# A change to a kernel

A Trainium2 kernel in raw Bass. Each change is traced through the code before it is run; then its result is given, and at the end why.

## The inputs

From the reference program:

~~~python
kernel_name = 'mk_decoder_postln_d1_seqx_r8_c7ff98'
~~~

The reference program's inputs, by name, type and shape:

~~~text
x: float32 [16, 64, 128]
ctx_1024: float32 [16, 64, 128]
L0_attn_W_in_o: float32 [128, 512]
L0_attn_b_in_o: float32 [512]
L0_attn_W_out_o: float32 [256, 128]
L0_attn_b_out_o: float32 [128]
L0_attn_W_in_i: float32 [256, 512]
L0_attn_conv_w: float32 [256, 4]
L0_attn_conv_b: float32 [256]
L0_attn_W_xp: float32 [256, 160]
L0_attn_W_dt: float32 [128, 256]
L0_attn_b_dt: float32 [256]
L0_attn_A_log: float32 [256, 16]
L0_attn_D_skip: float32 [256]
L0_attn_W_out_i: float32 [256, 256]
L0_xattn_Wq_w: float32 [128, 128]
L0_xattn_Wq_b: float32 [128]
L0_xattn_Wk_w: float32 [128, 128]
L0_xattn_Wk_b: float32 [128]
L0_xattn_Wv_w: float32 [128, 128]
L0_xattn_Wv_b: float32 [128]
L0_xattn_Wo_w: float32 [128, 128]
L0_xattn_Wo_b: float32 [128]
L0_ffn_w1_w: float32 [512, 128]
L0_ffn_w1_s: float32 [512]
L0_ffn_w2_w: float32 [512, 128]
L0_ffn_w2_s: float32 [512]
L0_ffn_h1_w: float32 [512, 512]
L0_ffn_h1_s: float32 [512]
L0_ffn_h2_w: float32 [512, 512]
L0_ffn_h2_s: float32 [512]
L0_ffn_w3_w: float32 [128, 512]
L0_ffn_w3_s: float32 [128]
~~~

## The kernel

This version passes the check below. Parts that the changes do not touch are left out, as marked.

~~~python
from contextlib import ExitStack
import concourse.bass as bass
from concourse import mybir
import numpy as np
ALU = mybir.AluOpType
AX = mybir.AxisListType
ACT = mybir.ActivationFunctionType
F32 = mybir.dt.float32
BF16 = mybir.dt.bfloat16
P = 128
BATCH, SEQ = 16, 64
TOKENS = BATCH * SEQ
BLOCKS = 4
T = TOKENS // BLOCKS
SEQS = T // SEQ
PAIRS = SEQS // 2
TILES = T // P
INNER = 256
CH = INNER // P
# ... lines 20 to 22 left out
GROUP = 4
GROUPS = STEPS // GROUP
TAPS = 4
HEADS, DK = 16, 8
# ... lines 27 to 32 stand in the diff
DA_RING = 2
CHUNK = 2
B_RING, C_RING = 2, 2
RING = 4
WARM_UP = 18
KEEP = 2
MATS = [("win_xT", CH * P), ("win_i", CH * 2 * INNER), ("cwT", INNER), ("wxpT", INNER), ("wdt", INNER), ("wbc", CH * BC),
        ("win_z", INNER), ("ident", P), ("mean", P), ("centre", P), ("ones", P), ("headblk", P), ("headsel", HEADS),
# ... lines 41 to 48 stand in the diff
    for name, w in parts:
        at[name] = (n, n + w)
        n += w
    return at, n
MAT_AT, MAT_COLS = columns(MATS)
VEC_AT, VEC_COLS = columns(VECS)
LOADS = [("win_xT", "win_i"), ("cwT", "wbc"), ("win_z", "headsel"), ("wkT", "wvT"), ("wouto", "w3"), ("wouti", "wqT"), ("w1T", "h2T")]
LANES = {
    "front": (("xm",), ("delta",), ("bc",), ("soft",), ("soft_end",)),
    "gates": (("gate_m",), ("gate_z",)),
    "kv": (("keys",), ("key_norm",), ("values",)),
# ... lines 60 to 67 stand in the diff
    "pe": """
# ... lines 69 to 113 stand in the diff
        scan_out:4 scan_in:6 soft_end:1 scan_in:7 scan_in:8 scan_out:5 scan_out:6 scan_in:9 scan_out:7 scan_in:10
        scan_out:8 scan_in:11 scan_in:12 scan_out:9 scan_out:10 scan_out:11 scan_in:13 scan_in:14 scan_in:15
        soft_end:2 scan_out:12 scan_out:13 scan_out:14 scan_out:15 query:0 scan_in:16 scan_in:17 scan_in:18
        scan_out:16 scan_in:19 scan_in:20 scan_out:17 scan_out:18 scan_out:19 scan_in:21 scan_out:20 scan_in:22
# ... lines 118 to 133 left out
def filled_in(step):
    kind, *at = step
    if kind == "attend":
# ... lines 137 to 145 stand in the diff
            "centre_w": [("wc",), ("w3c",)], "centre_b": [("bias",)]}.get(kind, [])
def emptied_in(step, engine):
    kind, *at = step
    if engine == "act":
        if kind == "attend":
            return [("s", at[0], 2 * at[1]), ("s", at[0], 2 * at[1] + 1)]
        one = {"xm": "xm", "gate_m": "zm", "gate_z": "z", "keys": "k", "norm_scale": "var", "query": "q", "query_norm": "ssq",
               "hid1": "h1", "hid2": "h2"}
        if kind in one:
            return [(one[kind], *at)]
        return {"prep": [("wfz",)], "prep2": [("wxd",)], "centre_w": [("wc",), ("w3c",)]}.get(kind, [])
    if kind == "attend_out":
# ... lines 158 to 168 stand in the diff
    emptied, emptier = {}, {}
    for engine in ("act", "dve"):
        keys_of = [key for step in steps[engine] for key in emptied_in(step, engine)]
        emptied.update((key, n + 1) for n, key in enumerate(keys_of))
        emptier.update((key, engine) for key in keys_of)
    with ExitStack() as ctx:
        def sb(name, shape, dt=F32):
            return ctx.enter_context(nc.sbuf_tensor(name, [P, *shape], dt))
        def psum(name, shape):
            return ctx.enter_context(nc.psum_tensor(name, [P, *shape], F32))
        def sem(name):
            return ctx.enter_context(nc.semaphore(name))
        mat = sb("mat", [MAT_COLS])
        vec = sb("vec", [VEC_COLS])
        cw_row = sb("cw_row", [TAPS, INNER])
        bv_row = sb("bv_row", [P])
        s3_centre = sb("s3_centre", [P])
        x = sb("x", [TOKENS])
        kv = sb("kv", [TOKENS])
# ... lines 188 to 197 left out
        xc, zgate, mgate, delta, du = ([sb(f"{n}{b}", [CH, T]) for b in range(KEEP)]
# ... lines 199 to 204 left out
        prod = [sb(f"prod{i}", [GROUP + i, CH, T, SG]) for i in range(GROUPS)]
        keysT = [sb(f"keys{b}", [T]) for b in range(KEEP)]
        vmask = [sb(f"vmask{b}", [PAIRS, HG, VROW]) for b in range(KEEP)]
        ssk, rk = (sb(n, [TILES, HEADS]) for n in ("ssk", "rk"))
# ... lines 209 to 220 stand in the diff
        x2 = [sb(f"x2_{i}", [T]) for i in range(2)]
        final = [sb(f"final{i}", [T]) for i in range(2)]
        def m(name):
            return mat[:, MAT_AT[name][0]:MAT_AT[name][1]]
        def v(name):
            return vec[:, VEC_AT[name][0]:VEC_AT[name][1]]
        ident, mean, ones = m("ident"), m("mean"), m("ones")
        spent = [mat[:, 0:512], mat[:, 512:1024], cw_row[:, 0:2, :].rearrange("p k c -> p (k c)"), cw_row[:, 2:4, :].rearrange("p k c -> p (k c)")]
# ... lines 229 to 235 stand in the diff
        no_decay = sem("no_decay_at_starts")
        small = sem("small_ready")
        a_exp = sem("a_exp_ready")
        bias_ready = sem("conv_bias_ready")
        soft_rest = sem("softplus_rest_step")
        log_one_ready = sem("log_one_ready")
        soft_act = sem("softplus_act_step")
        soft_dve = sem("softplus_dve_step")
        soft_step = sem("softplus_step")
        bc_stored = sem("bc_stored")
        b_loaded = [sem(f"b_loaded{i}") for i in range(B_RING)]
        c_loaded = [sem(f"c_loaded{i}") for i in range(C_RING)]
        decay_ready = sem("decay_ready")
        in_ready = sem("scan_input_ready")
        scanned = sem("scanned")
        product = sem("output_product")
        reduced = sem("reduced")
        skip_ready = sem("skip_ready")
        y_ready = sem("gated_y_ready")
        rk_ready = sem("rk_ready")
# ... lines 256 to 262 stand in the diff
        stored = [sem(f"stored{i}") for i in range(2)]
        block = ctx.enter_context(nc.Block())
        def tile(key):
            return bank[number[key] % WORK_BANKS]
        def wait_emptied(eng, key):
            eng.wait_ge(used[emptier[key]], emptied[key])
        def wait_filled(eng, key):
            eng.wait_ge(filled, number[key] + 1)
        def wait_bank_free(eng, key):
            n = number[key]
            if n >= WORK_BANKS:
                wait_emptied(eng, work[n - WORK_BANKS])
# ... lines 275 to 291 left out
        def mask_queries(eng, engine, b):
# ... lines 293 to 295 left out
            engine.tensor_tensor(qmask[:, :, :], q[:, None, :].broadcast_to([P, HI, T]), v("hmask")[:, :, None].broadcast_to([P, HI, T]),
                                 ALU.mult).then_inc(qm_ready, 1)
        @block.sync
        def _(sp):
            def load(name, dst, src):
                sp.dma_start(dst, src).then_inc(loaded[name], 16)
# ... lines 302 to 304 left out
            def prep():
                load_mats(0)
                load("vec", vec[:, :], vecs)
                load("cw", cw_row[:, :, :].rearrange("p k c -> p (k c)"), cw.broadcast_to([P, TAPS * INNER]))
                load("x", x[:, :], xT)
                for n in range(1, 3):
# ... lines 311 to 316 stand in the diff
                wait_emptied(sp, ("bc", b))
                sp.dma_start(scratch[b, :, :], bc_row[0:BC, :]).then_inc(bc_stored, 16)
            def fetch(b, first):
                rows = scratch[b, first:first + CHUNK * SG, :].rearrange("n t -> (n t)")
                return rows.unsqueeze(0).broadcast_to([P, CHUNK * SG * T])
            def b_fetch(c):
                b, n = divmod(c * CHUNK, STEPS)
                sp.wait_ge(bc_stored, 16 * (b + 1))
                if c >= B_RING:
                    sp.wait_ge(in_ready, CHUNK * (c - B_RING + 1))
                sp.dma_start(b_buf[c % B_RING][:, :, :].rearrange("p n t -> p (n t)"), fetch(b, SG * n)).then_inc(b_loaded[c % B_RING], 16)
            def c_fetch(c):
                b, n = divmod(c * CHUNK, STEPS)
                sp.wait_ge(bc_stored, 16 * (b + 1))
                if c >= C_RING:
                    sp.wait_ge(product, CHUNK * (c - C_RING + 1))
# ... lines 333 to 336 left out
            parts_of = {"prep": prep, "bc_store": bc_store, "b_fetch": b_fetch, "c_fetch": c_fetch, "store": store}
# ... lines 338 to 343 left out
        def _(pe):
            mm = nc.tensor.matmul
            def wait_mats(*names):
                for n in names:
                    pe.wait_ge(loaded[n], 16)
            def prep():
# ... lines 350 to 374 left out
            def prep2():
# ... lines 376 to 381 left out
            def xm(b):
# ... lines 383 to 387 left out
                for c in range(CH):
                    o = tile(("xm", b))[:, c * T:(c + 1) * T].rearrange("p (s t) -> p s t", t=SEQ)
                    for k in range(TAPS - 1, -1, -1):
                        late = TAPS - 1 - k
                        mm(o[:, :, late:], wf4[:, k, c * P:(c + 1) * P], xs[:, :, 0:SEQ - late], start=(late == 0), stop=False,
                           skip_group_check=True)
# ... lines 394 to 398 left out
            def gate_m(b):
# ... lines 400 to 405 left out
            def gate_z(b):
# ... lines 407 to 411 left out
            def delta_(b):
# ... lines 413 to 417 left out
                        i = mm(tile(("dl", b))[:, c * T:(c + 1) * T], wxd[:, k, c * P:(c + 1) * P], xc[b % KEEP][:, k, :], start=(k == 0), stop=(k == CH - 1))
                i.then_inc(filled, 1)
            def bc(b):
# ... lines 421 to 423 left out
                wait_bank_free(pe, ("bc", b))
                for k in range(CH):
                    i = mm(tile(("bc", b))[0:BC, 0:T], wbc[:, k, :], xc[b % KEEP][:, k, :], start=(k == 0), stop=(k == CH - 1))
                i.then_inc(filled, 1)
            def centre_w():
                wait_mats("win_z", "wouto")
                wait_bank_free(pe, ("wc",))
                for k in range(CH + 1):
                    w = m("wouto")[:, k * P:(k + 1) * P] if k < CH else m("wo")
# ... lines 433 to 439 stand in the diff
            def centre_b():
                wait_mats("win_z")
                wait_bank_free(pe, ("bias",))
                mm(tile(("bias",))[:, 0:2], m("centre"), v("b_out_bo"), start=True, stop=True).then_inc(filled, 1)
            def keys(b):
                wait_mats("kv", "wkT")
                wait_bank_free(pe, ("k", b))
                mm(tile(("k", b))[:, 0:T], m("wkT"), kv[:, tok(b)], start=True, stop=True).then_inc(filled, 1)
            def key_norm(b):
                wait_bank_free(pe, ("ssk", b))
                wait_emptied(pe, ("k", b))
                for t in range(TILES):
                    i = mm(tile(("ssk", b))[:, t * HEADS:(t + 1) * HEADS], k2[:, t * P:(t + 1) * P], m("headsel"), start=True, stop=True)
                i.then_inc(filled, 1)
# ... lines 454 to 463 stand in the diff
                wait_bank_free(pe, ("oi", b))
                pe.wait_ge(y_ready, b + 1)
                w = m("wouti").rearrange("p (k n) -> p k n", k=CH)
                for c in range(CH):
                    for k in range(CH):
                        i = mm(tile(("oi", b))[:, c * T:(c + 1) * T], w[:, k, c * P:(c + 1) * P], yg[:, k, :], start=(k == 0), stop=(k == CH - 1))
                i.then_inc(filled, 1)
            def proj_out(b):
                wait_bank_free(pe, ("d1", b))
                mm(tile(("d1", b))[:, 0:T], m("centre"), x[:, tok(b)], start=True, stop=False)
                wait_emptied(pe, ("oi", b))
# ... lines 475 to 477 left out
                i.then_inc(filled, 1)
            def norm_var(b, i_):
# ... lines 480 to 483 left out
            def query(b):
# ... lines 485 to 487 left out
            def query_norm(b):
# ... lines 489 to 491 left out
            def attend(b, h):
# ... lines 493 to 495 left out
                two = (2 * h, 2 * h + 1)
# ... lines 497 to 507 left out
            def attend_out(b):
# ... lines 509 to 513 left out
                for p in range(PAIRS):
                    for i_ in range(HI):
                        for g in range(HG):
                            for e in range(2):
# ... lines 518 to 521 left out
                                if (p, i_, g) == (PAIRS - 1, HI - 1, HG - 1):
                                    i.then_inc(filled, 1)
            def attn_out(b):
                wait_bank_free(pe, ("d2", b))
                mm(tile(("d2", b))[:, 0:T], ident, x1[:, :], start=True, stop=False)
                wait_emptied(pe, ("o", b, 1))
# ... lines 528 to 546 stand in the diff
                wait_bank_free(pe, ("d3", b))
# ... lines 548 to 562 stand in the diff
        @block.scalar
        def _(act):
            act_ = nc.scalar.activation
            table = [None]
# ... lines 567 to 576 left out
            def prep():
# ... lines 578 to 584 left out
            def prep2():
# ... lines 586 to 605 left out
            def gate_m(b):
# ... lines 607 to 614 left out
                i.then_inc(used["act"], 1)
            def gate_z(b):
                silu_tanh()
                if b == 0:
                    act.wait_ge(small, 1)
                if b >= KEEP:
                    wait_emptied(act, ("oi", b - KEEP))
                wait_filled(act, ("z", b))
                for c in range(CH):
                    i = act_(zgate[b % KEEP][:, c, :], tile(("z", b))[:, c * T:(c + 1) * T], ACT.Tanh, bias=half_bz[:, c:c + 1], scale=0.5)
# ... lines 625 to 630 stand in the diff
            def soft(b):
                exp_ln()
                act.wait_ge(soft_act, 3 * b + 1)
# ... lines 634 to 641 stand in the diff
                exp_ln()
                b, n = divmod(s, STEPS)
                if s == 0:
                    act.wait_ge(small, 2)
# ... lines 646 to 657 left out
            def skip(b):
# ... lines 659 to 664 left out
            def keys(b):
# ... lines 666 to 672 left out
            def norm_var(b, i):
# ... lines 674 to 682 left out
            def norm_scale(b, i):
                exp_ln()
                k, n = norm_kind(i), norm_number(b, i)
                before = {1: ("d2", b - 1), 2: ("d1", b), 3: ("d3", b - 1)}[i]
# ... lines 687 to 692 left out
            def query(b):
# ... lines 694 to 699 left out
                act_(q2[:, :], tile(("q", b))[:, 0:T], ACT.Square, bias=v("bq")).then_inc(used["act"], 1)
            def query_norm(b):
# ... lines 702 to 705 left out
                act_(rq[:, :], tile(("ssq", b))[:, 0:T], ACT.Ln, bias=v("eps")[:, 1:2]).then_inc(used["act"], 1)
                wait_emptied(act, ("ssq", b))
                act_(rq[:, :], rq[:, :], ACT.Exp, scale=-1.0).then_inc(rq_ready, 1)
            def attend(b, h):
                for g in (2 * h, 2 * h + 1):
                    if b > 0 and g == 0:
                        wait_filled(act, ("o", b - 1, 1))
                    wait_filled(act, ("s", b, g))
# ... lines 714 to 737 stand in the diff
        @block.vector
        def _(dve):
            vec_ = nc.vector
            def prep():
                starts = decay[:, :, :, :, :].rearrange("p r k c (s t) -> p (r k c s) t", t=SEQ)[:, :, 0:1]
                vec_.memset(starts, 0.0).then_inc(no_decay, 1)
                dve.wait_ge(loaded["vec"], 16)
                vec_.tensor_scalar(half_bz[:, :], v("b_z"), 0.5, None, ALU.mult).then_inc(small, 1)
                vec_.tensor_reduce(wsum[:, :], v("conv_w").rearrange("p (c k) -> p c k", c=CH), axis=AX.X, op=ALU.add).then_inc(bias_ready, 1)
                dve.wait_ge(a_exp, 1)
                vec_.tensor_scalar(neg_a[:, :], neg_a[:, :], -1.0, None, ALU.mult).then_inc(small, 1)
                dve.wait_ge(loaded["cw"], 16)
                wait_filled(dve, ("wfx",))
                vec_.tensor_tensor(wf4[:, :, :], cw_row[:, :, :], tile(("wfx",))[:, None, 0:INNER].broadcast_to([P, TAPS, INNER]),
                                   ALU.mult).then_inc(used["dve"], 1)
                wait_filled(dve, ("bf",))
                vec_.tensor_copy(bf[:, 0:CH], tile(("bf",))[:, 0:CH]).then_inc(used["dve"], 1)
                dve.wait_ge(loaded["cwT"], 16)
                wait_filled(dve, ("bfr",))
                r3 = slice(0, TAPS - 1)
                vec_.scalar_tensor_tensor(out=corr[r3, :], in0=tile(("bfr",))[r3, 0:INNER], scalar=-1.0, in1=m("cwT")[r3, :],
                                          op0=ALU.mult, op1=ALU.mult).then_inc(used["dve"], 1)
                wait_emptied(dve, ("bf",))
                dve.wait_ge(bias_ready, 1)
                vec_.tensor_tensor(wsum[:, :], wsum[:, :], bf[:, 0:CH], ALU.mult).then_inc(bias_ready, 1)
                dve.wait_ge(bias_ready, 2)
                vec_.tensor_tensor(conv_bias[:, :], wsum[:, :], v("conv_b"), ALU.add).then_inc(bias_ready, 1)
# ... lines 765 to 775 stand in the diff
            def bc(b):
                if b > 0:
                    dve.wait_ge(bc_stored, 16 * b)
                wait_filled(dve, ("bc", b))
                vec_.tensor_copy(bc_row[0:BC, :], tile(("bc", b))[0:BC, 0:T]).then_inc(used["dve"], 1)
            def delta_(b):
# ... lines 782 to 785 left out
                    i = vec_.tensor_scalar(pre[:, c, :], tile(("dl", b))[:, c * T:(c + 1) * T], v("b_dt")[:, c:c + 1], 0.0,
                                           ALU.add, ALU.max)
                i.then_inc(soft_dve, 1)
            def soft(b):
                dve.wait_ge(soft_act, 3 * b + 3)
                e = tile(("dl", b))[:, :].rearrange("p (c t) -> p c t", c=CH)
# ... lines 792 to 801 left out
            def soft_end(b):
                if b == 0:
                    soft_end_of(dve, vec_, b)
            def scan(s):
# ... lines 806 to 810 left out
            def reduce(g):
# ... lines 812 to 819 left out
                dst = part.rearrange("p (c t) -> p c t", c=CH) if last else prod[-1][:, GROUP, :, :, 0]
                vec_.tensor_reduce(dst.rearrange("p c t -> p (c t)") if last else dst, prod[n][:, :, :, :, :].rearrange("p q c t k -> p (c t) q k"),
                                   axis=AX.XY, op=ALU.add).then_inc(reduced, 1)
            def key_norm(b):
                wait_filled(dve, ("ssk", b))
                vec_.tensor_scalar(ssk[:, :, :].rearrange("p t h -> p (t h)"), tile(("ssk", b))[:, 0:TILES * HEADS], L2_EPS, None,
                                   ALU.add).then_inc(used["dve"], 1)
                wait_emptied(dve, ("ssk", b))
                vec_.reciprocal(rk[:, :, :], ssk[:, :, :]).then_inc(rk_ready, 1)
            def values(b):
# ... lines 830 to 835 left out
                for p in range(PAIRS):
                    src = tile(("v", b))[:, p * P:(p + 1) * P].rearrange("p (g i d) -> p g i d", g=HG, i=HI)
                    dst = vmask[b % KEEP][:, p, :, :].rearrange("p g (i w) -> p g i w", i=HI)[:, :, :, 0:DK]
                    scale = rk[:, p, :].rearrange("p (g i) -> p g i", g=HG)[:, :, :, None].broadcast_to([P, HG, HI, DK])
# ... lines 840 to 848 left out
            def gate_out(b):
# ... lines 850 to 854 left out
                                          in1=tile(("oi", b))[:, :].rearrange("p (c t) -> p c t", c=CH),
                                          op0=ALU.add, op1=ALU.mult).then_inc(used["dve"], 1)
            def norm_apply(b, i):
# ... lines 858 to 867 left out
                elif i == 1:
                    wait_filled(dve, ("d2", b - 1))
                elif b >= 2:
                    wait_filled(dve, ("d3", b - 2))
                dst = x1 if i == 1 else x2[b % 2]
                vec_.scalar_tensor_tensor(out=dst[:, :], in0=dev, scalar=b_centred[:, i - 1:i], in1=root[k][:, :],
                                          op0=ALU.add, op1=ALU.mult).then_inc(used["dve"], 1)
            def query(b):
                if b == BLOCKS - 1:
                    mask_queries(dve, vec_, b)
            def attend_out(b):
                dve.wait_ge(rq_ready, b + 1)
                if b > 0:
                    wait_filled(dve, ("d2", b - 1))
                for e in range(2):
                    wait_filled(dve, ("o", b, e))
                    h, r = (t[:, :].rearrange("p (a e q) -> p a e q", a=PAIRS, e=2)[:, :, e, :] for t in (heads_out, rq))
# ... lines 885 to 900 stand in the diff
            for kind, *at in steps["dve"]:
                if kind in parts_of:
                    parts_of[kind](*at)
        @block.gpsimd
        def _(pool):
# ... lines 906 to 931 left out
            def soft_end(b):
                if b > 0:
                    soft_end_of(pool, nc.gpsimd, b)
            def query(b):
                if b < BLOCKS - 1:
                    mask_queries(pool, nc.gpsimd, b)
            parts_of = {"scan_in": scan_in, "scan_out": scan_out, "soft_end": soft_end, "query": query}
# ... lines 939 to 941 left out
def kernel(**inputs):
# ... lines 943 to 947 left out
    def col(w):
        return np.reshape(w, (-1, P)).T
# ... lines 950 to 964 left out
    vectors = {
        "b_x": col(a["attn_b_in_o"][:INNER]), "b_z": col(a["attn_b_in_o"][INNER:]),
        "conv_w": rows(a["attn_conv_w"]), "conv_b": col(a["attn_conv_b"]), "b_dt": col(a["attn_b_dt"]),
# ... lines 968 to 974 stand in the diff
    arrays = {
        "xT": np.ascontiguousarray(a["x"].reshape(TOKENS, P).T),
        "ctxT": np.ascontiguousarray(a["ctx_1024"].reshape(TOKENS, P).T),
# ... lines 978 to 984 stand in the diff
    scratch = nc.dram_tensor("bc_scratch", [BLOCKS, BC, T], F32, kind="Internal").ap()
    decoder_layer(nc, *args, scratch, out)
    r = run_bass_kernel_spmd(nc, [arrays], core_ids=[0])
    return r.results[0]["outT"].T.reshape(BATCH, SEQ, P)
~~~

## The check

Each version is built for the chip and then run in the instruction-level simulator with its race detector on. The run must end, and the outputs must be finite and agree with the reference within bounds. A version can fail by a data race, a semaphore race, a deadlock, NaN or inf, wrong values, a read of memory that it has not written, or a refusal by the build. The simulator fills memory that was never written with NaN and refuses most reads of bytes that still belong to an earlier tile.

## Change 1, to the kernel above

~~~diff
--- before.py
+++ after.py
@@ -27,6 +27,7 @@
 HG, HI = 4, 4
 HID = 512
 FT = HID // P
+FP = FT // 2
 VROW = HI * (32 + DK)
 BC = 2 * STATES
 WORK_BANKS = 4
@@ -41,8 +42,7 @@
         ("wkT", P), ("wvT", P), ("wouto", CH * P), ("wo", P), ("w3", FT * P), ("wouti", CH * INNER), ("wqT", P),
         ("w1T", HID), ("w2T", HID), ("h1T", FT * HID), ("h2T", FT * HID)]
 VECS = [("b_x", CH), ("b_z", CH), ("conv_w", CH * TAPS), ("conv_b", CH), ("b_dt", CH), ("a_log", CH * STATES),
-        ("d_skip", CH), ("b_out_bo", 2), ("bq", 1), ("bk", 1), ("s1", FT), ("s2", FT), ("h1s", FT),
-        ("h2s", FT), ("s3", 1), ("hmask", HI), ("early", SEQS * (TAPS - 1)), ("eps", 2)]
+        ("d_skip", CH), ("b_out_bo", 2), ("bq", 1), ("bk", 1), ("s3", 1), ("hmask", HI), ("early", SEQS * (TAPS - 1)), ("eps", 2)]
 LN_EPS, L2_EPS = 1e-5, 1e-8
 def columns(parts):
     at, n = {}, 0
@@ -60,8 +60,7 @@
     "attn": (("skip",), ("mamba_y",), ("gate_out",), ("proj_out",), ("norm_var", 1), ("norm_scale", 1), ("norm_apply", 1),
              ("query",), ("query_norm",), ("attend", 0), ("attend", 1), ("attend_out",), ("attn_out",),
              ("norm_var", 2), ("norm_scale", 2), ("norm_apply", 2)),
-    "ffn": (("gate_up", 0), ("gate_up", 1), ("gate_up", 2), ("gate_up", 3), ("hid1", 0), ("hid1", 1), ("hid1", 2),
-            ("hid1", 3), ("hid2", 0), ("hid2", 1), ("hid2", 2), ("hid2", 3), ("down",), ("norm_var", 3),
+    "ffn": (("gate_up", 0), ("gate_up", 1), ("hid1", 0), ("hid1", 1), ("hid2", 0), ("hid2", 1), ("down",), ("norm_var", 3),
             ("norm_scale", 3), ("norm_apply", 3)),
 }
 ORDER = {
@@ -69,45 +68,39 @@
         prep xm:0 prep2 bc:0 delta:0 xm:1 gate_m:0 gate_m:1 gate_z:1 bc:1 delta:1 xm:2 gate_z:0 keys:0 bc:2
         key_norm:0 centre_w centre_b delta:2 xm:3 gate_m:2 gate_out:0 proj_out:0 norm_var:0:1 values:0 keys:1
         query:0 gate_z:2 bc:3 delta:3 query_norm:0 attend:0:0 attend:0:1 attend_out:0 gate_out:1 key_norm:1 values:1
-        attn_out:0 norm_var:0:2 keys:2 gate_up:0:0 gate_up:0:1 gate_up:0:2 gate_up:0:3 proj_out:1 norm_var:1:1
-        hid1:0:0 hid1:0:1 hid1:0:2 hid1:0:3 query:1 key_norm:2 query_norm:1 hid2:0:0 hid2:0:1 hid2:0:2 hid2:0:3
-        attend:1:0 attend:1:1 keys:3 attend_out:1 gate_out:2 attn_out:1 norm_var:1:2 down:0 norm_var:0:3 gate_up:1:0
-        gate_up:1:1 gate_up:1:2 gate_up:1:3 values:2 proj_out:2 hid1:1:0 norm_var:2:1 hid1:1:1 hid1:1:2 query:2
-        hid1:1:3 query_norm:2 hid2:1:0 hid2:1:1 hid2:1:2 attend:2:0 attend:2:1 hid2:1:3 gate_m:3 attend_out:2
-        gate_z:3 attn_out:2 gate_out:3 norm_var:2:2 down:1 norm_var:1:3 gate_up:2:0 gate_up:2:1 gate_up:2:2
-        gate_up:2:3 proj_out:3 hid1:2:0 norm_var:3:1 hid1:2:1 hid1:2:2 query:3 key_norm:3 values:3 query_norm:3
-        attend:3:0 hid1:2:3 attend:3:1 hid2:2:0 attend_out:3 hid2:2:1 hid2:2:2 attn_out:3 hid2:2:3 norm_var:3:2
-        down:2 norm_var:2:3 gate_up:3:0 gate_up:3:1 gate_up:3:2 gate_up:3:3 hid1:3:0 hid1:3:1 hid1:3:2 hid1:3:3
-        hid2:3:0 hid2:3:1 hid2:3:2 hid2:3:3 down:3 norm_var:3:3
+        attn_out:0 norm_var:0:2 keys:2 gate_up:0:0 gate_up:0:1 proj_out:1 norm_var:1:1
+        hid1:0:0 hid1:0:1 query:1 key_norm:2 query_norm:1 hid2:0:0 hid2:0:1         attend:1:0 attend:1:1 keys:3 attend_out:1 gate_out:2 attn_out:1 norm_var:1:2 down:0 norm_var:0:3 gate_up:1:0
+        gate_up:1:1 values:2 proj_out:2 hid1:1:0 norm_var:2:1 hid1:1:1 query:2
+        query_norm:2 hid2:1:0 hid2:1:1 attend:2:0 attend:2:1 gate_m:3 attend_out:2
+        gate_z:3 attn_out:2 gate_out:3 norm_var:2:2 down:1 norm_var:1:3 gate_up:2:0 gate_up:2:1         proj_out:3 hid1:2:0 norm_var:3:1 hid1:2:1 query:3 key_norm:3 values:3 query_norm:3
+        attend:3:0 attend:3:1 hid2:2:0 attend_out:3 hid2:2:1 attn_out:3 norm_var:3:2
+        down:2 norm_var:2:3 gate_up:3:0 gate_up:3:1 hid1:3:0 hid1:3:1         hid2:3:0 hid2:3:1 down:3 norm_var:3:3
     """,
     "act": """
         prep xm:0 prep2 delta:0 soft:0 skip:0 xm:1 gate_m:0 gate_m:1 decay:0 delta:1 decay:1 decay:2 decay:3 decay:4
         gate_z:1 decay:5 decay:6 soft:1 decay:7 xm:2 decay:8 keys:0 gate_z:0 decay:9 decay:10 centre_w delta:2
         decay:11 skip:1 soft:2 decay:12 decay:13 gate_m:2 norm_var:0:1 xm:3 decay:14 norm_scale:0:1 keys:1 decay:15
         decay:16 delta:3 query:0 soft:3 gate_z:2 query_norm:0 attend:0:0 attend:0:1 decay:17 decay:18 decay:19
-        norm_var:0:2 decay:20 decay:21 norm_scale:0:2 keys:2 decay:22 gate_up:0:0 gate_up:0:1 skip:2 gate_up:0:2
-        gate_up:0:3 norm_var:1:1 norm_scale:1:1 decay:23 decay:24 hid1:0:0 hid1:0:1 hid1:0:2 hid1:0:3 query:1
-        decay:25 decay:26 query_norm:1 hid2:0:0 hid2:0:1 hid2:0:2 hid2:0:3 attend:1:0 attend:1:1 keys:3 decay:27
+        norm_var:0:2 decay:20 decay:21 norm_scale:0:2 keys:2 decay:22 gate_up:0:0 gate_up:0:1 skip:2         norm_var:1:1 norm_scale:1:1 decay:23 decay:24 hid1:0:0 hid1:0:1 query:1
+        decay:25 decay:26 query_norm:1 hid2:0:0 hid2:0:1 attend:1:0 attend:1:1 keys:3 decay:27
         norm_var:1:2 decay:28 norm_scale:1:2 norm_var:0:3 decay:29 norm_scale:0:3 gate_up:1:0 gate_up:1:1
-        gate_up:1:2 gate_up:1:3 decay:30 norm_var:2:1 decay:31 norm_scale:2:1 hid1:1:0 hid1:1:1 hid1:1:2 query:2
-        skip:3 hid1:1:3 query_norm:2 hid2:1:0 hid2:1:1 hid2:1:2 attend:2:0 attend:2:1 hid2:1:3 gate_m:3 gate_z:3
-        norm_var:2:2 norm_scale:2:2 norm_var:1:3 norm_scale:1:3 gate_up:2:0 gate_up:2:1 gate_up:2:2 gate_up:2:3
-        norm_var:3:1 norm_scale:3:1 hid1:2:0 hid1:2:1 hid1:2:2 query:3 query_norm:3 attend:3:0 hid1:2:3 attend:3:1
-        hid2:2:0 hid2:2:1 hid2:2:2 norm_var:3:2 hid2:2:3 norm_scale:3:2 norm_var:2:3 norm_scale:2:3 gate_up:3:0
-        gate_up:3:1 gate_up:3:2 gate_up:3:3 hid1:3:0 hid1:3:1 hid1:3:2 hid1:3:3 hid2:3:0 hid2:3:1 hid2:3:2 hid2:3:3
-        norm_var:3:3 norm_scale:3:3
+        decay:30 norm_var:2:1 decay:31 norm_scale:2:1 hid1:1:0 hid1:1:1 query:2
+        skip:3 query_norm:2 hid2:1:0 hid2:1:1 attend:2:0 attend:2:1 gate_m:3 gate_z:3
+        norm_var:2:2 norm_scale:2:2 norm_var:1:3 norm_scale:1:3 gate_up:2:0 gate_up:2:1         norm_var:3:1 norm_scale:3:1 hid1:2:0 hid1:2:1 query:3 query_norm:3 attend:3:0 attend:3:1
+        hid2:2:0 hid2:2:1 norm_var:3:2 norm_scale:3:2 norm_var:2:3 norm_scale:2:3 gate_up:3:0
+        gate_up:3:1 hid1:3:0 hid1:3:1 hid2:3:0 hid2:3:1         norm_var:3:3 norm_scale:3:3
     """,
     "dve": """
-        prep bc:0 prep2 delta:0 soft:0 soft_end:0 scan:0 bc:1 scan:1 delta:1 scan:2 scan:3 scan:4 scan:5 soft:1
+        prep bc:0 prep2 delta:0 soft:0 soft_end:0 scan:0 bc:1 scan:1 delta:1 scan:2 fold:0 scan:3 fold:1 scan:4 fold:2 scan:5 soft:1
         scan:6 bc:2 reduce:0 key_norm:0 scan:7 centre_b scan:8 scan:9 reduce:1 delta:2 mamba_y:0 scan:10 scan:11
         gate_out:0 scan:12 soft:2 reduce:2 scan:13 norm_apply:0:1 values:0 scan:14 scan:15 bc:3 delta:3 soft:3
         reduce:3 mamba_y:1 scan:16 scan:17 attend_out:0 scan:18 gate_out:1 key_norm:1 scan:19 scan:20 values:1
-        norm_apply:0:2 gate_up:0:0 gate_up:0:1 gate_up:0:2 gate_up:0:3 scan:21 scan:22 norm_apply:1:1 scan:23
+        norm_apply:0:2 gate_up:0:0 gate_up:0:1 scan:21 scan:22 norm_apply:1:1 scan:23
         scan:24 key_norm:2 reduce:4 reduce:5 mamba_y:2 scan:25 attend_out:1 scan:26 scan:27 gate_out:2
-        norm_apply:1:2 scan:28 norm_apply:0:3 gate_up:1:0 gate_up:1:1 gate_up:1:2 scan:29 gate_up:1:3 values:2
+        norm_apply:1:2 scan:28 norm_apply:0:3 gate_up:1:0 gate_up:1:1 scan:29 values:2
         norm_apply:2:1 reduce:6 scan:30 scan:31 reduce:7 attend_out:2 mamba_y:3 gate_out:3 norm_apply:2:2
-        norm_apply:1:3 gate_up:2:0 gate_up:2:1 gate_up:2:2 gate_up:2:3 norm_apply:3:1 key_norm:3 query:3 values:3
-        attend_out:3 norm_apply:3:2 norm_apply:2:3 gate_up:3:0 gate_up:3:1 gate_up:3:2 gate_up:3:3 norm_apply:3:3
+        norm_apply:1:3 gate_up:2:0 gate_up:2:1 norm_apply:3:1 key_norm:3 query:3 values:3
+        attend_out:3 norm_apply:3:2 norm_apply:2:3 gate_up:3:0 gate_up:3:1 norm_apply:3:3
     """,
     "pool": """
         scan_in:0 scan_in:1 scan_in:2 scan_out:0 scan_out:1 scan_out:2 scan_in:3 scan_in:4 scan_in:5 scan_out:3
@@ -137,9 +130,11 @@
         return [("s", at[0], 2 * at[1]), ("s", at[0], 2 * at[1] + 1)]
     if kind == "attend_out":
         return [("o", at[0], 0), ("o", at[0], 1)]
+    if kind == "gate_up":
+        return [("g", *at), ("u", *at)]
     one = {"xm": "xm", "gate_m": "zm", "gate_z": "z", "delta": "dl", "bc": "bc", "keys": "k", "key_norm": "ssk", "values": "v",
            "gate_out": "oi", "proj_out": "d1", "norm_var": "var", "query": "q", "query_norm": "ssq",
-           "attn_out": "d2", "gate_up": "gu", "hid1": "h1", "hid2": "h2", "down": "d3"}
+           "attn_out": "d2", "hid1": "h1", "hid2": "h2", "down": "d3"}
     if kind in one:
         return [(one[kind], *at)]
     return {"prep": [("wfx",), ("bf",), ("bfr",), ("wfz",)], "prep2": [("bfm",), ("wxd",)],
@@ -158,11 +153,13 @@
         return [("o", at[0], 0), ("o", at[0], 1)]
     if kind == "norm_apply":
         return [(f"d{at[1]}", at[0])]
-    one = {"soft": "dl", "bc": "bc", "key_norm": "ssk", "values": "v", "gate_out": "oi", "gate_up": "gu"}
+    if kind == "gate_up":
+        return [("g", *at), ("u", *at)]
+    one = {"soft": "dl", "bc": "bc", "key_norm": "ssk", "values": "v", "gate_out": "oi"}
     if kind in one:
         return [(one[kind], *at)]
     return {"prep": [("wfx",), ("bf",), ("bfr",)], "prep2": [("bfm",)], "centre_b": [("bias",)]}.get(kind, [])
-def decoder_layer(nc, xT, ctxT, mats, vecs, bv, cw, scratch, out):
+def decoder_layer(nc, xT, ctxT, mats, vecs, bv, cw, srow, scratch, out):
     steps = schedule()
     work = [key for step in steps["pe"] for key in filled_in(step)]
     number = {key: n for n, key in enumerate(work)}
@@ -209,12 +206,13 @@
         b_centred = sb("b_centred", [2])
         wouto_wo_c = sb("wouto_wo_c", [CH + 1, P])
         w3_c = sb("w3_c", [FT, P])
-        pre, expo, logt, trunc, rest, gated, yg = (sb(n, [CH, T]) for n in ("pre", "expo", "logt", "trunc", "rest", "gated", "yg"))
+        pre, expo, trunc, rest, gated, yg = (sb(n, [CH, T]) for n in ("pre", "expo", "trunc", "rest", "gated", "yg"))
+        logt = expo
         hid_a, hid_b = (sb(n, [FT, T]) for n in ("hid_a", "hid_b"))
         hid_c = hid_a
+        s_row = [h.rearrange("p k t -> p (k t)")[:, n * HID:(n + 1) * HID] for h in (hid_a[:, :, :], hid_b[:, :, :]) for n in range(2)]
         qmask = sb("qmask", [HI, T])
-        up = [sb(f"up{i}", [T]) for i in range(2)]
-        half_s1, half_s12 = sb("half_s1", [FT]), sb("half_s12", [FT])
+        up = [sb(f"up{i}", [2, T]) for i in range(FP)]
         sq, root = ({k: sb(f"{n}_{k}", [T]) for k in ("attn", "ffn")} for n in ("sq", "root"))
         k2, x1, q, q2, rq, heads_out = (sb(n, [T]) for n in ("k2", "x1", "q", "q2", "rq", "heads_out"))
         part = mat[:, MAT_AT["cwT"][0]:MAT_AT["cwT"][0] + CH * T]
@@ -229,7 +227,7 @@
         attn = [a.rearrange("p (a i t) -> p a i t", a=PAIRS, i=HI) for a in spent]
         decay = psum("decay", [DA_RING, SG, CH, T])
         bank = [psum(f"work{i}", [512]) for i in range(WORK_BANKS)]
-        loaded = {n: sem(f"loaded_{n}") for n in ("vec", "x", "kv", "bv", "cw", *(a for a, _ in LOADS))}
+        loaded = {n: sem(f"loaded_{n}") for n in ("vec", "x", "kv", "bv", "cw", "srow", *(a for a, _ in LOADS))}
         filled = sem("work_filled")
         used = {"act": sem("work_used_by_act"), "dve": sem("work_used_by_dve")}
         zeroed = sem("zeroed")
@@ -256,7 +254,8 @@
         k_ready = sem("keys_ready")
         sq_ready = {k: sem(f"squares_ready_{k}") for k in ("attn", "ffn")}
         root_ready = {k: sem(f"root_ready_{k}") for k in ("attn", "ffn")}
-        up_ready, up_gated = sem("up_ready"), sem("up_gated")
+        up_ready = sem("up_ready")
+        folded = sem("scales_folded")
         q_ready = sem("q_ready")
         qm_ready = sem("qmask_ready")
         rq_ready = sem("rq_ready")
@@ -311,6 +310,9 @@
                     load_mats(n)
                 load("kv", kv[:, :], ctxT)
                 load("bv", bv_row[0:1, :], bv)
+                for n, h in enumerate((hid_a, hid_b)):
+                    two = slice(n * 2 * HID, (n + 1) * 2 * HID)
+                    sp.dma_start(h[:, :, :].rearrange("p k t -> p (k t)"), srow[:, two].broadcast_to([P, 2 * HID])).then_inc(loaded["srow"], 16)
                 for n in range(3, len(LOADS)):
                     load_mats(n)
             def bc_store(b):
@@ -433,7 +435,7 @@
                     i = mm(tile(("wc",))[:, k * P:(k + 1) * P], w, m("centre"), start=True, stop=True)
                 i.then_inc(filled, 1)
                 wait_bank_free(pe, ("w3c",))
-                pe.wait_ge(small, 4)
+                pe.wait_ge(small, 3)
                 for k in range(FT):
                     i = mm(tile(("w3c",))[:, k * P:(k + 1) * P], m("w3")[:, k * P:(k + 1) * P], s3_centre[:, :], start=True, stop=True)
                 i.then_inc(filled, 1)
@@ -454,10 +456,11 @@
             def values(b):
                 wait_mats("bv")
                 wait_bank_free(pe, ("v", b))
+                mm(tile(("v", b))[:, 0:TILES * P].rearrange("p (t n) -> p t n", t=TILES), ones[0:1, :],
+                   bv_row[0:1, None, :].broadcast_to([1, TILES, P]), start=True, stop=False, skip_group_check=True)
                 for t in range(TILES):
-                    o = tile(("v", b))[:, t * P:(t + 1) * P]
-                    mm(o, kv[:, b * T + t * P:b * T + (t + 1) * P], m("wvT"), start=True, stop=False)
-                    i = mm(o, ones[0:1, :], bv_row[0:1, :], start=False, stop=True)
+                    i = mm(tile(("v", b))[:, t * P:(t + 1) * P], kv[:, b * T + t * P:b * T + (t + 1) * P], m("wvT"), start=False,
+                           stop=True, skip_group_check=True)
                 i.then_inc(filled, 1)
             def gate_out(b):
                 wait_mats("wouti")
@@ -528,19 +531,25 @@
                 wait_emptied(pe, ("wc",))
                 mm(tile(("d2", b))[:, 0:T], wouto_wo_c[:, CH, :], heads_out[:, :], start=False, stop=True).then_inc(filled, 1)
             def gate_up(b, j):
-                wait_mats("w1T")
+                pe.wait_ge(folded, 2)
                 wait_emptied(pe, ("d2", b))
-                wait_bank_free(pe, ("gu", b, j))
-                for n, w in enumerate(("w1T", "w2T")):
-                    i = mm(tile(("gu", b, j))[:, n * T:(n + 1) * T], m(w)[:, j * P:(j + 1) * P], x2[b % 2][:, :], start=True, stop=True)
-                i.then_inc(filled, 1)
-            def hid_layer(key, w, src, before):
+                for key, w in (("g", "w1T"), ("u", "w2T")):
+                    wait_bank_free(pe, (key, b, j))
+                    for n in range(2):
+                        i = mm(tile((key, b, j))[:, n * T:(n + 1) * T], m(w)[:, (2 * j + n) * P:(2 * j + n + 1) * P], x2[b % 2][:, :],
+                               start=True, stop=True)
+                    i.then_inc(filled, 1)
+            def hid_layer(key, w, src, source, ready):
                 w = m(w).rearrange("p (k n) -> p k n", k=FT)
                 def part_(b, j):
+                    pe.wait_ge(folded, ready)
                     wait_bank_free(pe, (key, b, j))
-                    for k in range(FT):
-                        wait_emptied(pe, (before, b, k))
-                        i = mm(tile((key, b, j))[:, 0:T], w[:, k, j * P:(j + 1) * P], src[:, k, :], start=(k == 0), stop=(k == FT - 1))
+                    for n in range(2):
+                        for k in range(FT):
+                            if n == 0 and k % 2 == 0:
+                                wait_emptied(pe, (source, b, k // 2))
+                            c = (2 * j + n) * P
+                            i = mm(tile((key, b, j))[:, n * T:(n + 1) * T], w[:, k, c:c + P], src[:, k, :], start=(k == 0), stop=(k == FT - 1))
                     i.then_inc(filled, 1)
                 return part_
             def down(b):
@@ -548,15 +557,16 @@
                 wait_emptied(pe, ("w3c",))
                 mm(tile(("d3", b))[:, 0:T], ident, x2[b % 2][:, :], start=True, stop=False)
                 for k in range(FT):
-                    wait_emptied(pe, ("h2", b, k))
+                    if k % 2 == 0:
+                        wait_emptied(pe, ("h2", b, k // 2))
                     i = mm(tile(("d3", b))[:, 0:T], w3_c[:, k, :], hid_c[:, k, :], start=False, stop=(k == FT - 1))
                 i.then_inc(filled, 1)
             parts_of = {"prep": prep, "prep2": prep2, "xm": xm, "gate_m": gate_m, "gate_z": gate_z, "delta": delta_, "bc": bc,
                         "centre_w": centre_w, "centre_b": centre_b, "keys": keys, "key_norm": key_norm, "values": values,
                         "gate_out": gate_out, "proj_out": proj_out, "norm_var": norm_var, "query": query,
                         "query_norm": query_norm, "attend": attend, "attend_out": attend_out, "attn_out": attn_out,
-                        "gate_up": gate_up, "hid1": hid_layer("h1", "h1T", hid_a, "gu"),
-                        "hid2": hid_layer("h2", "h2T", hid_b, "h1"), "down": down}
+                        "gate_up": gate_up, "hid1": hid_layer("h1", "h1T", hid_a, "u", 3),
+                        "hid2": hid_layer("h2", "h2T", hid_b, "h1", 4), "down": down}
             for kind, *at in steps["pe"]:
                 if kind in parts_of:
                     parts_of[kind](*at)
@@ -625,6 +635,8 @@
                 i.then_inc(used["act"], 1)
             def delta_(b):
                 wait_filled(act, ("dl", b))
+                if b > 0:
+                    act.wait_ge(soft_rest, 2 * b)
                 for c in range(CH):
                     i = act_(expo[:, c, :], tile(("dl", b))[:, c * T:(c + 1) * T], ACT.Abs, bias=v("b_dt")[:, c:c + 1])
                 i.then_inc(soft_act, 1)
@@ -634,8 +646,6 @@
                 act.wait_ge(soft_dve, b + 1)
                 e = tile(("dl", b))[:, :]
                 act_(e, expo[:, :, :].rearrange("p c t -> p (c t)"), ACT.Exp, scale=-1.0).then_inc(soft_act, 1)
-                if b > 0:
-                    act.wait_ge(soft_rest, 2 * b)
                 act.wait_ge(soft_act, 3 * b + 2)
                 act_(logt[:, :, :].rearrange("p c t -> p (c t)"), e, ACT.Ln, bias=1.0).then_inc(soft_act, 1)
             def decay_(s):
@@ -714,24 +724,23 @@
                     act_(attn[g][:, :, :, :].rearrange("p a i t -> p (a i t)"), tile(("s", b, g))[:, :], ACT.Square).then_inc(used["act"], 1)
             def gate_up(b, j):
                 gelu_tanh()
-                n = b * FT + j
-                wait_filled(act, ("gu", b, j))
-                if n >= 2:
-                    act.wait_ge(up_gated, n - 1)
-                act_(up[j % 2][:, :], tile(("gu", b, j))[:, 0:T], ACT.Tanh, scale=half_s1[:, j:j + 1]).then_inc(up_ready, 1)
-            def gelu_layer(key, dst, scale, reader):
+                wait_filled(act, ("g", b, j))
+                if b > 0:
+                    wait_emptied(act, ("g", b - 1, j))
+                act_(up[j][:, :, :].rearrange("p n t -> p (n t)"), tile(("g", b, j))[:, :], ACT.Tanh).then_inc(up_ready, 1)
+            def gelu_layer(key, dst, reader):
                 def part_(b, j):
                     gelu_tanh()
                     wait_filled(act, (key, b, j))
                     if b > 0 and j == 0:
                         wait_filled(act, reader(b - 1))
-                    act_(dst[:, j, :], tile((key, b, j))[:, 0:T], ACT.Gelu, scale=v(scale)[:, j:j + 1]).then_inc(used["act"], 1)
+                    act_(dst[:, 2 * j:2 * j + 2, :].rearrange("p n t -> p (n t)"), tile((key, b, j))[:, :], ACT.Gelu).then_inc(used["act"], 1)
                 return part_
             parts_of = {"prep": prep, "prep2": prep2, "xm": xm, "gate_m": gate_m, "gate_z": gate_z, "centre_w": centre_w,
                         "delta": delta_, "soft": soft, "decay": decay_, "skip": skip, "keys": keys, "norm_var": norm_var,
                         "norm_scale": norm_scale, "query": query, "query_norm": query_norm, "attend": attend, "gate_up": gate_up,
-                        "hid1": gelu_layer("h1", hid_b, "h1s", lambda b: ("h2", b, FT - 1)),
-                        "hid2": gelu_layer("h2", hid_c, "h2s", lambda b: ("d3", b))}
+                        "hid1": gelu_layer("h1", hid_b, lambda b: ("h2", b, FP - 1)),
+                        "hid2": gelu_layer("h2", hid_c, lambda b: ("d3", b))}
             for kind, *at in steps["act"]:
                 if kind in parts_of:
                     parts_of[kind](*at)
@@ -765,11 +774,17 @@
             def prep2():
                 wait_filled(dve, ("bfm",))
                 vec_.tensor_copy(bf[:, CH:2 * CH], tile(("bfm",))[:, 0:CH]).then_inc(used["dve"], 1)
-                vec_.tensor_scalar(half_s1[:, :], v("s1"), 0.5, None, ALU.mult).then_inc(small, 1)
                 dve.wait_ge(loaded["win_z"], 16)
                 vec_.tensor_scalar(s3_centre[:, :], m("centre"), v("s3")[:, 0:1], None, ALU.mult).then_inc(small, 1)
-                dve.wait_ge(small, 3)
-                vec_.tensor_tensor(half_s12[:, :], half_s1[:, :], v("s2"), ALU.mult).then_inc(small, 1)
+            def fold(n):
+                dve.wait_ge(loaded["srow"], 32)
+                dve.wait_ge(loaded["w1T"], 16)
+                if n == 0:
+                    vec_.scalar_tensor_tensor(out=m("w1T"), in0=m("w1T"), scalar=0.5, in1=s_row[0], op0=ALU.mult, op1=ALU.mult).then_inc(folded, 1)
+                    vec_.tensor_tensor(m("w2T"), m("w2T"), s_row[1], ALU.mult).then_inc(folded, 1)
+                    return
+                w = m(f"h{n}T").rearrange("p (k n) -> p k n", k=FT)
+                vec_.tensor_tensor(w, w, s_row[n + 1][:, None, :].broadcast_to([P, FT, HID]), ALU.mult).then_inc(folded, 1)
             def centre_b():
                 wait_filled(dve, ("bias",))
                 vec_.tensor_copy(b_centred[:, :], tile(("bias",))[:, 0:2]).then_inc(used["dve"], 1)
@@ -885,16 +900,16 @@
                     vec_.tensor_tensor(h, tile(("o", b, e))[:, 0:PAIRS * SEQ].rearrange("p (a q) -> p a q", a=PAIRS), r,
                                        ALU.mult).then_inc(used["dve"], 1)
             def gate_up(b, j):
-                n, ps, h = b * FT + j, tile(("gu", b, j)), hid_a[:, j, :]
-                dve.wait_ge(up_ready, n + 1)
+                h = hid_a[:, 2 * j:2 * j + 2, :].rearrange("p n t -> p (n t)")
+                dve.wait_ge(up_ready, b * FP + j + 1)
                 if b > 0 and j == 0:
                     wait_filled(dve, ("d3", b - 1))
-                vec_.scalar_tensor_tensor(out=h, in0=up[j % 2][:, :], scalar=1.0, in1=ps[:, 0:T], op0=ALU.add,
-                                          op1=ALU.mult).then_inc(up_gated, 1)
-                dve.wait_ge(up_gated, n + 1)
-                vec_.scalar_tensor_tensor(out=h, in0=ps[:, T:2 * T], scalar=half_s12[:, j:j + 1], in1=h, op0=ALU.mult,
-                                          op1=ALU.mult).then_inc(used["dve"], 1)
-            parts_of = {"prep": prep, "prep2": prep2, "centre_b": centre_b, "bc": bc, "delta": delta_, "soft": soft,
+                vec_.scalar_tensor_tensor(out=h, in0=up[j][:, :, :].rearrange("p n t -> p (n t)"), scalar=1.0, in1=tile(("g", b, j))[:, :],
+                                          op0=ALU.add, op1=ALU.mult).then_inc(used["dve"], 1)
+                wait_emptied(dve, ("g", b, j))
+                wait_filled(dve, ("u", b, j))
+                vec_.tensor_tensor(h, tile(("u", b, j))[:, :], h, ALU.mult).then_inc(used["dve"], 1)
+            parts_of = {"prep": prep, "prep2": prep2, "fold": fold, "centre_b": centre_b, "bc": bc, "delta": delta_, "soft": soft,
                         "soft_end": soft_end, "scan": scan, "reduce": reduce, "key_norm": key_norm, "values": values,
                         "mamba_y": mamba_y, "gate_out": gate_out, "norm_apply": norm_apply, "query": query,
                         "attend_out": attend_out, "gate_up": gate_up}
@@ -968,7 +983,7 @@
         "a_log": rows(a["attn_A_log"]), "d_skip": col(a["attn_D_skip"]),
         "b_out_bo": np.stack([a["attn_b_out_o"], a["xattn_Wo_b"]], 1),
         "bq": col(a["xattn_Wq_b"]), "bk": col(a["xattn_Wk_b"]),
-        "s1": col(a["ffn_w1_s"]), "s2": col(a["ffn_w2_s"]), "h1s": col(a["ffn_h1_s"]), "h2s": col(a["ffn_h2_s"]), "s3": col(a["ffn_w3_s"]),
+        "s3": col(a["ffn_w3_s"]),
         "hmask": (heads[:, None] % HI == np.arange(HI)).astype(f),
         "early": np.tile(np.arange(TAPS - 1) < TAPS - 1 - np.arange(P)[:, None], (1, SEQS)).astype(f),
         "eps": np.tile(np.array([LN_EPS, L2_EPS], f), (P, 1))}
@@ -978,7 +993,8 @@
         "mats": np.ascontiguousarray(np.concatenate([parts[n] for n, _ in MATS], 1)),
         "vecs": np.ascontiguousarray(np.concatenate([vectors[n] for n, _ in VECS], 1)),
         "bv": np.ascontiguousarray(a["xattn_Wv_b"].reshape(1, P)),
-        "cw": np.ascontiguousarray(a["attn_conv_w"].T.reshape(1, TAPS * INNER))}
+        "cw": np.ascontiguousarray(a["attn_conv_w"].T.reshape(1, TAPS * INNER)),
+        "srow": np.ascontiguousarray(np.concatenate([a[f"ffn_{n}_s"] for n in ("w1", "w2", "h1", "h2")]).reshape(1, 4 * HID))}
     nc = bacc.Bacc("TRN2", target_bir_lowering=False, num_devices=1)
     args = [nc.dram_tensor(n, list(v.shape), mybir.dt.from_np(v.dtype), kind="ExternalInput").ap() for n, v in arrays.items()]
     out = nc.dram_tensor("outT", [P, TOKENS], F32, kind="ExternalOutput").ap()
~~~

### Trace

1. Hunks in order.
- `FP = FT // 2` = 2.
- `VECS` loses s1, s2, h1s, h2s (16 columns).
- `LANES` and `ORDER`: two ffn parts instead of four; `fold:0..2` on dve after scan:2, 3, 4.
- `filled_in`/`emptied_in`: key `gu` becomes `g` and `u`, both emptied by dve.
- New argument `srow`.
- `logt = expo`; `s_row` views of `hid_a`/`hid_b`; `up` becomes [2,T]; `half_s1`, `half_s12` go.
- Semaphores `loaded["srow"]` and `folded` come, `up_gated` goes.
- Two broadcast DMAs on sp.
- PE: `small` 4→3, `values` bias first, `gate_up`, `hid_layer`, `down`.
- ACT: the `soft_rest` wait moves to `delta_`; paired Tanh/Gelu.
- DVE: `prep2`, `fold`, `gate_up`.
- Host: `srow` array.

2. Aliasing of `logt` and `expo`. Within a block: Abs writes expo (soft_act 3b+1), Exp reads it and writes PSUM `e` (3b+2), then `act.wait_ge(soft_act, 3 * b + 2)` precedes Ln, which overwrites expo (3b+3). Dve `soft` waits 3b+3. So Exp is done reading before Ln writes. Across blocks: could Abs of b+1 overwrite a log still being read? `delta_` now waits `soft_rest >= 2b`, the same threshold that guarded the Ln overwrite, and it stands before the Abs. ACT has soft:0 before delta:1, soft:1 before delta:2, soft:2 before delta:3, so Exp never sees the next Abs. The dve `soft` body (lines 792 to 801) and `soft_end_of` are left out; whether they touch `expo` is unseen.

3. Can the moved wait hang? For b=1, soft and soft_end of block 0 are on dve before scan:0, needing soft_act 3. For b=2, ACT reaches delta:2 after decay:10, already in block 1's steps, and pool has soft_end:1 before scan_in:7. For b=3, delta:3 follows decay:16 (block 2), with soft_end:2 before scan_in:16. The increments of block b need soft_act 3b+3, which comes after the wait, so no later increment can satisfy it.

4. `s_row`. hid_a is 4*256 = 1024 columns, so views 0..3 are w1, w2 (hid_a) and h1, h2 (hid_b), matching the host concatenation. Two DMAs give 32 on one semaphore and the only printed wait is 32, so partial counts cannot mislead. `fold` also waits `loaded["w1T"]` = 16, the load that spans w1T to h2T. The sp issues all of this in prep; lines 302 to 304 are left out.

5. When are those views overwritten? First writer of hid_a: dve `gate_up(0,0)`, after `up_ready >= 1`, after Tanh, after g filled, after PE `folded >= 2`, so both reads in fold:0 are done. First writer of hid_b: ACT `hid1(0,0)`, columns 0:2, after PE waited `folded >= 3`. Part 1 writes columns 2:4, which is `s_row[3]`, read by fold:2 (folded 4), yet PE waited only 3. Is that a race? PE hid1 also waits for `("u",0,0)` and `("u",0,1)` emptied, incremented by dve instructions much later than fold:2. The Trainium skill (PSUM page) says the VectorE queue is strict FIFO, and dve waits on its own completions in between, so this orders them.

6. Arithmetic. Old: (tanh(.5 s1 g)+1)·g·u·.5·s1·s2. New w1T carries .5·s1 and w2T carries s2: (tanh(g')+1)·g'·u', equal. h1T and h2T are viewed `p (k n)` with n the output feature; the row scale runs over n and repeats over k, equal to the old per-output-partition scale.

7. `small`: dve gives 1 (half_bz), 2 (neg_a), 3 (s3_centre). PE's 3 covers s3_centre; ACT's visible waits are 1 and 2. Other waits may sit in omitted lines, so that is not decided here.

8. `values`: start=True bias matmul covers all 256 columns used in the bank and sets their bits; both kv matmuls use start=False on 128 columns each and add. K=1 operands, output [128,2,128], within one bank. Both groups sum bias plus product.

9. gate_up hazards. g and u are 512 fp32 each, exactly one bank; the two start=True halves run one after the other, the first complete. Tanh reads g, then dve reads it after `up_ready >= b*2+j+1` (1, 2, 3 … 8). `up[j]` is rewritten only after `("g", b-1, j)` is emptied, which is the dve read of up. The second dve op waits g emptied (its own h) and u filled. Each dve op has one PSUM input. hid_a reuse waits d3 of b-1; hid_b waits h2(b-1,1); hid2's write of hid_a follows PE's h1 parts in order.

10. Removed `wait_mats("w1T")`: `folded >= 2`, 3, 4 imply the load and the scaling of w1T/w2T, h1T, h2T respectively. `down` waits h2 parts 0 and 1.

11. Deadlock over four banks. From d2_0 = 0: var02 1, k2 2, g00 3, u00 4, g01 5, u01 6, d1_1 7, var11 8, h100 9, h101 10, q1 11, ssk2 12, ssq1 13, h200 14, h201 15, s 16-19, k3 20, o 21-22, oi2 23, d2_1 24. Fill 5 needs norm_scale:0:2 and 6 needs keys:2, both before ACT gate_up:0:0. Fill 7 needs g00, 9 needs both u; dve does these before norm_apply:1:1. Fill 11 needs d1_1 emptied by norm_apply:1:1, behind scan:22, whose decay:22 precedes ACT's gate_up. Fill 16 needs key_norm:2 behind scan:24, with decay:24 before hid1 on ACT.

12. Middle: d3_0 26, var03 27, g10 28, u10 29, g11 30, u11 31. Fill 28 needs norm_apply:1:2, 30 needs norm_apply:0:3, 31 needs norm_scale:0:3; all precede the readers. v2 32, d1_2 33, h110 34, var21 35, h111 36: 36 needs values:2 behind scan:29, whose decay:29 is earlier on ACT. Block 2: g20 follows oi3 emptied by gate_out:3, g21 follows norm_apply:1:3. Its tail h220 70 needs s0, h221 73 needs s3, d2_3 74 needs h220; ACT runs attends, hid2:2:0, hid2:2:1, norm_var:3:2. Block 3: g30 after norm_apply:3:2, h130 after g30, h230 after g31, h231 after u31. No cycle.

13. Space: logt frees 2 KiB, up adds 2 KiB, vec and half_s shrink. `fold` as a schedule name depends on omitted `schedule()`, which already handles `prep2` and `centre_b` tokens outside the printed lanes.

14. Weighing: no printed line yields a fault. The riskiest accesses are the Abs write into expo, closed by `act.wait_ge(soft_rest, 2 * b)` before the Abs, and the hid_b overwrite after fold:2, closed by the wait on `("u", 0, k // 2)`. The forecast is a pass, with residual risk in the omitted softplus and schedule lines.

Verdict before the run: it passes the check (chance of passing: 87 in 100).

### Result

The version passed the check.

## Why change 1 passed

A near version was refused by the build:

~~~text
AssertionError: ran out of SBUF while allocating tensor final0 (dt.float32[128, 256]); need 1024B, have 96B (base=229248, top=229344)
  line 1003, in kernel: decoder_layer(nc, *args, scratch, out)
  line 220, in decoder_layer: final = [sb(f"final{i}", [T]) for i in range(2)]
  line 174, in sb: return ctx.enter_context(nc.sbuf_tensor(name, [P, *shape], dt))
~~~

From that version to this one (the hunks that bear on the fault; 5 others are left out):

~~~diff
--- before.py
+++ after.py
@@ -208,5 +207,6 @@
         wouto_wo_c = sb("wouto_wo_c", [CH + 1, P])
         w3_c = sb("w3_c", [FT, P])
-        pre, expo, logt, trunc, rest, gated, yg = (sb(n, [CH, T]) for n in ("pre", "expo", "logt", "trunc", "rest", "gated", "yg"))
+        pre, expo, trunc, rest, gated, yg = (sb(n, [CH, T]) for n in ("pre", "expo", "trunc", "rest", "gated", "yg"))
+        logt = expo
         hid_a, hid_b = (sb(n, [FT, T]) for n in ("hid_a", "hid_b"))
         hid_c = hid_a
~~~

The tightest place is SBUF space. The message puts the refusal at `final0`: it needs 1024 B and has 96 B. `final1` needs another 1024 B, so the near version lacked 2048 - 96 = 1952 B. The printed difference recovers the space. `logt = expo` drops a [2, 256] fp32 buffer, 2048 B per partition, 96 B more than the lack. Change 1 also removes s1, s2, h1s and h2s from `VECS`, 16 columns or 64 B; whether the near version still had them is not printed. The rule, that all buffers must fit, comes from the message. The 64 B alone would not have sufficed.

The alias then needs order. Inside a block, `act.wait_ge(soft_act, 3 * b + 2)` holds Ln until Exp has read `expo`. Between blocks, `act.wait_ge(soft_rest, 2 * b)` now stands before Abs, the first write of the shared buffer. In the kernel before change 1 it stood before Ln, enough for a separate `logt`.

The loop order in `hid_layer` matters too: it finishes the n=0 group before it opens n=1 in the same bank. By the skill's PSUM page a start matmul clears the whole bank's bits in its quadrants, so with n=1 opened earlier, n=0's next product would overwrite its partial sum (not run).

On a chip. No chip run of this version is shown, and a pass in the simulator leaves that open.

The trace in hindsight. The forecast was right. Step 13 touches the constraint that the near version broke. Its sizes hold: `up` grows from 2048 to 4096 B, `logt` frees 2048 B, `vec` loses 64 B, and `half_s1` with `half_s12` go, a net fall from the passing kernel. The step gave no byte total for the last two and did not see how narrow the margin was. Step 2 covers the order that the alias needs.

Step 2 left the softplus body and `soft_end_of` open, and step 13 `schedule()`; step 7 left other `small` waits open. The pass settles these for the simulator only. Step 9 treats the two halves of a bank correctly for this loop order.

To carry over. When a change enlarges one buffer in a nearly full SBUF and aliases another to pay for it, add up the change in bytes per partition, then check that the reuse wait stands before the first write of the shared buffer, not before the write of the old separate one.
